# A change to a kernel

A Trainium2 kernel in Tile for eight cores. Each change is traced through the code before it is run; then its result is given, and at the end why.

## The inputs

From the reference program:

~~~python
kernel_name = 'mk_seq_postln_d1_jaxref_r4_a7640d'
_drawn_inputs = setup_float32
def setup_float32(seed: int=0):
    np.random.seed(seed)
    _w = jnp.asarray
    def _L0_attn_setup():
        import jax, jax.numpy as jnp
        import numpy as np
        B, S, D, H = (2, 512, 512, 16)
        HD = D // H
        key = jax.random.key(0)
        kx, kq, kk, kv, ko = jax.random.split(key, 5)
        scale = 1.0 / np.sqrt(D)
        return {'x': jax.random.normal(kx, (B, S, D), dtype=jnp.float32), 'wq': jax.random.normal(kq, (D, D), dtype=jnp.float32) * scale, 'wk': jax.random.normal(kk, (D, D), dtype=jnp.float32) * scale, 'wv': jax.random.normal(kv, (D, D), dtype=jnp.float32) * scale, 'wo': jax.random.normal(ko, (D, D), dtype=jnp.float32) * scale}
    _L0_attn_in = _L0_attn_setup()
    def _L0_ffn_setup():
        import jax, jax.numpy as jnp
        import numpy as np
        RANK = 64
        SCALING = 1.0 / RANK
        TEMPERATURE = 1.0
        key = jax.random.key(0)
        k_x, k_a, k_b, k_w = jax.random.split(key, 4)
        B_, S, D = (4, 512, 512)
        E, R, O = (8, RANK, 512)
        x = jax.random.normal(k_x, (B_, S, D), dtype=jnp.float32)
        A = jax.random.normal(k_a, (E, R, D), dtype=jnp.float32) * (1.0 / np.sqrt(D))
        Bw = jax.random.normal(k_b, (E, O, R), dtype=jnp.float32) * 0.02
        Wr = jax.random.normal(k_w, (E, D), dtype=jnp.float32) * (1.0 / np.sqrt(D))
        br = jnp.zeros((E,), dtype=jnp.float32)
        return {'x': x, 'A': A, 'B': Bw, 'Wr': Wr, 'br': br}
    _L0_ffn_in = _L0_ffn_setup()
    _d = {'L0_attn_x': _L0_attn_in['x'], 'L0_attn_wq': _L0_attn_in['wq'], 'L0_attn_wk': _L0_attn_in['wk'], 'L0_attn_wv': _L0_attn_in['wv'], 'L0_attn_wo': _L0_attn_in['wo'], 'L0_ffn_A': _L0_ffn_in['A'], 'L0_ffn_B': _L0_ffn_in['B'], 'L0_ffn_Wr': _L0_ffn_in['Wr'], 'L0_ffn_br': _L0_ffn_in['br']}
    _x0 = _d['L0_attn_x']
    _d['L0_attn_x'] = jax.random.normal(jax.random.fold_in(jax.random.key(0), 1), (4, 1024, 512), dtype=_x0.dtype)
    del _x0
    return _d
def setup_float32(seed=0):
    import zlib
    import numpy as np
    out = dict(_drawn_inputs(seed))
    spreads = {'L0_ffn_br': (0.0, 0.8)}
    factors = {'L0_ffn_A': 8.0, 'L0_ffn_B': 8.0, 'L0_ffn_Wr': 8.0}
    for name, (base, spread) in spreads.items():
        noise = np.random.default_rng([zlib.crc32(name.encode()), seed]).standard_normal(out[name].shape)
        drawn = base * np.exp(spread * noise) if base else spread * noise
        out[name] = jnp.asarray(drawn.astype(out[name].dtype))
    for name, factor in factors.items():
        out[name] = (out[name] * factor).astype(out[name].dtype)
    return out
def setup_inputs():
    return {k: jnp.asarray(v).astype(jnp.bfloat16) for k, v in setup_float32(0).items()}
~~~

## The kernel

This version passes the check below. Parts that the changes do not touch are left out, as marked.

~~~python
import concourse.bass as bass
import concourse.tile as tile
from concourse import mybir
from concourse.masks import make_identity
from concourse.replica_groups import get_cc_xor_peer_info
BF = mybir.dt.bfloat16
F32 = mybir.dt.float32
U32 = mybir.dt.uint32
ACT = mybir.ActivationFunctionType
OP = mybir.AluOpType
GROUP = [list(range(8))]
NQT = 4
SHIFT = 56.0
Z_MIN, Z_MAX = 1e-25, 1e36
ARMS = 128
PBUFS = 28
PRIO_PV = (27, 27.5, 28, 30)
PRIO_POST = (41, 41.5, 36)
LAT = 0.19
def input_shard_spec():
    return {
        "L0_attn_wo": ("hbm", ("core_a", "core_b")),
        "L0_ffn_A": ("hbm", None, ("core_a", "core_b")),
        "L0_ffn_B": (("core_a", "core_b"), "hbm", None),
    }
def kernel(tc, ins, outs):
    from contextlib import ExitStack
    with ExitStack() as ctx:
        Kernel(tc, ins, outs, ctx).run()
class Op:
    def __init__(self, eng, dur, fn, deps, prio, pool, n, rel):
        self.eng, self.dur, self.fn, self.prio = eng, dur, fn, prio
        self.deps = [(d, LAT) if isinstance(d, Op) else d for d in deps if d is not None]
        self.pool, self.n, self.rel = pool, n, rel
        self.end = None
class Plan:
    def __init__(self):
        self.ops, self.seq = [], 0
    def op(self, eng, dur, fn, deps=(), prio=100, pool=None, n=1, rel=()):
        o = Op(eng, dur, fn, deps, prio, pool, n, rel)
        o.idx = len(self.ops)
        self.ops.append(o)
        return o
# ... lines 44 to 117 left out
class Kernel:
    def __init__(self, tc, ins, outs, ctx):
        self.tc, self.nc, self.ins, self.out = tc, tc.nc, ins, outs[0]
        self.per = ctx.enter_context(tc.sbuf_pool(name="per", bufs=1))
        self.wk = ctx.enter_context(tc.sbuf_pool(name="wk", bufs=4))
        self.pp = ctx.enter_context(tc.sbuf_pool(name="pp", bufs=PBUFS))
        self.ps = ctx.enter_context(tc.psum_pool(name="ps", bufs=3))
        self.pm = ctx.enter_context(tc.psum_pool(name="pm", bufs=2))
        self.plan = Plan()
        self.t = {}
    def load(self):
        nc, per, ins = self.nc, self.per, self.ins
        x = ins["L0_attn_x"]
        w = {n: ins["L0_attn_" + n][:, :].rearrange("(t p) d -> p t d", p=128) for n in ("wq", "wk", "wv")}
        self.xs = per.tile([128, 4, 512], BF, name="xs")
        self.wraw = {n: per.tile([128, 2, 512], BF, name="raw" + n) for n in ("wq", "wk")}
        self.rraw = per.tile([128, 4, 128], BF, name="rraw")
        E = mybir.EngineType
        for arm in self.tc.SwitchCoreId([E.SP, E.Activation], n=ARMS):
            b, h = arm.logical % 8 // 2, arm.logical % 2
            xv = x[b, h * 512 : h * 512 + 512, :].rearrange("(t p) d -> p t d", p=128)
            j, ic = arm.logical % 2, arm.logical % 8 // 2
            cols = slice(ic * 128, ic * 128 + 128)
            nc.sync.dma_start(out=self.xs[:, 0, :], in_=xv[:, 0, :])
            nc.scalar.dma_start(out=self.xs[:, 1, :], in_=xv[:, 1, :])
            nc.sync.dma_start(out=self.wraw["wk"][:, 0, :], in_=w["wk"][:, 0, :])
            nc.scalar.dma_start(out=self.wraw["wq"][:, 0, :], in_=w["wq"][:, 0, :])
            nc.sync.dma_start(out=self.xs[:, 2:4, :], in_=xv[:, 2:4, :])
            for n in ("wk", "wq"):
                nc.sync.dma_start(out=self.wraw[n][:, 1, :], in_=w[n][:, 1, :])
            nc.sync.dma_start(out=self.rraw[:, 0:2, :], in_=w["wv"][:, 2 * j : 2 * j + 2, cols])
            for m, n in ((2, "wk"), (3, "wq")):
                nc.sync.dma_start(out=self.rraw[:, m, :], in_=w[n][:, 2 + j, cols])
        self.zero = per.tile([128, 512], BF, name="zero")
        nc.vector.memset(self.zero[:], 0.0)
        self.ident = per.tile([128, 128], BF, name="ident")
        make_identity(nc, self.ident[:])
        self.lraw = per.tile([128, 3, 2, 128], BF, name="lraw")
        nc.sync.dma_start(out=self.lraw[:, 0], in_=ins["L0_attn_wo"][:, :].rearrange("(t p) j -> p t j", p=128))
        nc.sync.dma_start(out=self.lraw[:, 1], in_=ins["L0_ffn_A"][:, :, :].rearrange("e r d -> (e r) d").rearrange("(t p) j -> p t j", p=128))
        for e in range(2):
            nc.sync.dma_start(out=self.lraw[:, 2, :, e * 64 : e * 64 + 64], in_=ins["L0_ffn_B"][e, :, :].rearrange("(t p) r -> p t r", p=128))
        self.wrs = per.tile([8, 512], BF, name="wrs")
        nc.sync.dma_start(out=self.wrs[:], in_=ins["L0_ffn_Wr"][:, :])
        self.brow = per.tile([1, 8], BF, name="brow")
        nc.sync.dma_start(out=self.brow[:], in_=ins["L0_ffn_br"][:].rearrange("(a e) -> a e", a=1))
        self.br = per.tile([128, 8], BF, name="br")
        nc.sync.dma_start(out=self.br[:], in_=ins["L0_ffn_br"][:].partition_broadcast(128))
        self.xT = [per.tile([128, 4, 256], BF, name=f"xT{i}") for i in range(2)]
        self.wT = {n: [per.tile([128, 4, 128], BF, name=f"{n}T{g}") for g in range(2)] for n in ("wq", "wk")}
        self.rmine = per.tile([128, 4, 128], BF, name="rmine")
        self.rall8 = per.tile([128, 8, 4, 128], BF, name="rall8")
        self.qT = [[per.tile([128, 256], BF, name=f"qT{g}{i}") for i in range(2)] for g in range(4)]
        self.kT = [[per.tile([128, 512], BF, name=f"kT{i}{g}") for g in range(4)] for i in range(2)]
        self.vA = [[per.tile([128, 2, 16, 33], BF, name=f"vA{i}{c}") for c in range(2)] for i in range(2)]
        for c in range(2):
            nc.gpsimd.memset(self.vA[0][c][:, :, :, 32:33], 1.0)
        self.lmine = per.tile([128, 3, 256], BF, name="lmine")
        self.lall = per.tile([128, 8, 3, 256], BF, name="lall")
        self.ones = per.tile([1, 128], BF, name="ones")
        nc.gpsimd.memset(self.ones[:], 1.0)
        self.WrT = per.tile([128, 4, 8], BF, name="WrT")
        self.iota = per.tile([128, 8], F32, name="iota")
        nc.gpsimd.iota(self.iota[:], pattern=[[1, 8]], base=0, channel_multiplier=0, allow_small_or_imprecise_dtypes=True)
        self.mhalf = per.tile([128, 1], F32, name="mhalf")
        nc.gpsimd.memset(self.mhalf[:], -0.5)
        self.rall = per.tile([128, NQT, 16, 1], F32, name="rall")
        self.flag = per.tile([128, 5], F32, name="flag")
        self.flags = per.tile([128, 8], F32, name="flags")
        nc.gpsimd.memset(self.flags[:], 0.0)
        self.flagb = per.tile([128, 2], BF, name="flagb")
        nc.gpsimd.memset(self.flagb[:], 1.0)
        self.flagi = per.tile([1, 1], mybir.dt.int32, name="flagi")
        self.xTF = per.tile([128, 4, 1024], BF, name="xTF")
        self.ao = [per.tile([128, 16, 32], BF, name=f"ao{i}") for i in range(NQT)]
        self.ga = [per.tile([128, 8, 512], BF, name=f"ga{i}") for i in range(NQT)]
    def op(self, *a, **kw):
        return self.plan.op(*a, **kw)
    def psum(self, pool, shape, dt):
        if pool == "m":
            return self.pm.tile(shape, dt, name="m", tag="m")
        return self.ps.tile(shape, dt, name="s", tag="s", offset=0)
    def through_psum(self, pe, shape, dt, cost, evacs, deps, prio, pool="m", parts=1):
        box = []
        def fill(i):
            if i == 0:
                box.append(self.psum(pool, shape, dt))
            pe(*box, *([i] if parts > 1 else []))
        p = first = self.op("P", cost / parts, lambda: fill(0), deps, prio, pool)
        for i in range(1, parts):
            p = self.op("P", cost / parts, (lambda i=i: fill(i)), [p], prio - 0.5)
        outs = [self.op(e, c, (lambda f=f: f(box[0])), [p], prio) for e, c, f in evacs]
        first.rel_ops = [outs[-1]]
        return outs
    def copy(self, eng, out, in_):
        if eng == "A":
            self.nc.scalar.copy(out, in_)
        else:
            self.nc.vector.tensor_copy(out, in_)
    def transposes(self, blocks, evacs, deps, prio, pool="m"):
        n = len(blocks)
        def pe(t):
            for j, b in enumerate(blocks):
                self.nc.tensor.transpose(t[:, j, :], b(), self.ident[:])
        return self.through_psum(pe, [128, n, 128], BF, 0.068 * n, evacs, deps, prio, pool)
    def tx(self, tt, deps, prio, pool="m", eng="V"):
        blocks = [(lambda dc=dc: self.xs[:, tt, dc * 128 : dc * 128 + 128]) for dc in range(4)]
        f = lambda t: self.copy(eng, self.xT[tt // 2][:, :, tt % 2 * 128 : tt % 2 * 128 + 128], t[:])
        return self.transposes(blocks, [(eng, 0.33 if eng == "V" else 0.48, f)], deps, prio, pool)
    def tw(self, n, j, deps, prio, pool="m", eng="V"):
        blocks = [(lambda ic=ic: self.wraw[n][:, j, ic * 128 : ic * 128 + 128]) for ic in range(4)]
        f = lambda t: self.copy(eng, self.wT[n][j][:], t[:])
        return self.transposes(blocks, [(eng, 0.33 if eng == "V" else 0.48, f)], deps, prio, pool)
    def weight(self, n, g, ic):
        if g < 2:
            return self.wT[n][g][:, ic, :]
        return self.rall8[:, 2 * ic + g - 2, 2 if n == "wk" else 3, :]
    def wv(self, ic):
        return self.rall8[:, 2 * ic : 2 * ic + 2, 0:2, :]
    def share(self, mine, every, sem, deps):
        def send():
            cc = self.cc
            inc = cc.remote_dma_broadcast_einops(every, mine, remote_sem=cc.sems[sem], local_sem=cc.sems[14], repeat="R p f -> S p R f")
            cc.wait_inc(cc.sems[sem], inc, acquire=[every])
        return self.op("G", 0.1, send, deps, 1)
    def rest_t(self, deps, prio):
        blocks = [(lambda j=j: self.rraw[:, j, :]) for j in range(4)]
        done = self.transposes(blocks, [("V", 0.33, lambda t: self.copy("V", self.rmine[:], t[:]))], deps, prio)
        return (self.share(self.rmine[:].rearrange("p m f -> p (m f)"), self.rall8[:].rearrange("p r m f -> p r (m f)"), 12, done), 5.0)
    def proj(self, n, g, i, deps, prio, pool="m", eng="V"):
        dst = self.qT[g][i][:] if n == "wq" else self.kT[0][g][:, 256 * i : 256 * i + 256]
        def pe(t, part):
            for ic in (2 * part, 2 * part + 1):
                self.nc.tensor.matmul(t[:], lhsT=self.weight(n, g, ic), rhs=self.xT[i][:, ic, :], start=(ic == 0), stop=(ic == 3))
        f = lambda t: self.copy(eng, dst, t[:])
        return self.through_psum(pe, [128, 256], F32, 0.52, [(eng, 0.33, f)], deps, prio, pool, 2)
    def vproj(self, c, deps, prio):
        def pe(t, part):
            for ic in (part,):
                self.nc.tensor.matmul(
                    t[:],
                    lhsT=self.xT[c // 2][:, ic, c % 2 * 128 : c % 2 * 128 + 128],
                    rhs=self.wv(ic),
                    start=(ic == 0),
                    stop=(ic == 3),
                )
        f = lambda t: self.copy("V", self.vA[0][c // 2][:, c % 2, :, 0:32], t[:].rearrange("p (h d) -> p h d", d=32))
        return self.through_psum(pe, [128, 512], F32, 1.06, [("V", 0.6, f)], deps, prio, parts=4)
    def exchange(self, src, dst, sem, deps):
        def send():
            for arm in self.tc.SwitchCoreId([mybir.EngineType.Pool], n=ARMS):
                to = get_cc_xor_peer_info(arm.logical, 1, node_id_4=arm.node_id_4)
                self.cc.remote_dma(
                    dst, src, remote_sem=self.cc.sems[sem], local_sem=self.cc.sems[13], pid=to.peer_pid, routing_id=to.peer_routing_id, dma_engine_mask=to.peer_dma_mask
                )
        def wait():
            for arm in self.tc.SwitchCoreId([mybir.EngineType.Pool], n=ARMS):
                to = get_cc_xor_peer_info(arm.logical, 1, node_id_4=arm.node_id_4)
                self.cc.wait_inc(self.cc.sems[sem], bin(to.peer_dma_mask).count("1"), acquire=[dst])
        return (self.op("G", 0.1, lambda: (send(), wait()), deps, 1), 2.6)
    def late_t(self, deps, prio):
        blocks = [(lambda m=m, t=t: self.lraw[:, m, t, :]) for m in range(3) for t in range(2)]
        def f(t):
            tv = t[:].rearrange("p (m t) o -> p m (t o)", m=3)
            self.copy("V", self.lmine[:, 0:2, :], tv[:, 0:2, :])
            self.nc.vector.tensor_scalar(out=self.lmine[:, 2, :], in0=tv[:, 2, :], scalar1=1.0 / 64.0, scalar2=None, op0=OP.mult)
        done = self.transposes(blocks, [("V", 0.6, f)], deps, prio)[-1]
        return [(self.share(self.lmine[:].rearrange("p m f -> p (m f)"), self.lall[:].rearrange("p r m f -> p r (m f)"), 4, [done]), 7.5)]
    def late(self, m, j):
        return self.lall[:, 2 * j : 2 * j + 2, m, :]
    def wr_t(self, deps, prio):
        def pe(t):
            for dc in range(4):
                self.nc.tensor.transpose(t[:, dc, :], self.wrs[:, dc * 128 : dc * 128 + 128], self.ident[0:8, 0:8])
        return self.through_psum(pe, [128, 4, 8], BF, 0.15, [("V", 0.1, lambda t: self.copy("V", self.WrT[:], t[:]))], deps, prio)
    def warm(self, n):
        t = self.psum("s", [128, 512], F32)
        for _ in range(n):
            self.nc.tensor.matmul(t[:], lhsT=self.zero[:, 0:128], rhs=self.zero[:], start=True, stop=True)
# ... lines 297 to 310 left out
    def exp(self, q, u):
        qts, g, src, cs = q
        p = self.pp.tile([128, 2, len(cs), 128 * len(qts)], BF, name="p", tag="p")
        self.nc.scalar.activation(p[:], self.s[q][u][:], ACT.Exp, bias=-SHIFT)
        for ci, c in enumerate(cs):
            for j, qt in enumerate(qts):
                for h in range(2):
                    self.P[qt, g, src, c, 2 * u + h] = p[:, h, ci, j * 128 : j * 128 + 128]
    def pv_pe(self, t, qt, g, srcs, heads=range(4)):
        for h in heads:
            for src in srcs:
                for c in range(4):
                    self.nc.tensor.matmul(
                        t[:, h, :],
                        lhsT=self.P[qt, g, src, c, h],
                        rhs=self.vA[src][c // 2][:, c % 2, g * 4 + h, :],
                        start=(src == 0 and c == 0 and h == 0),
                        stop=(src == 1 and c == 3 and h == 3),
                        skip_group_check=True,
                    )
    def pv_norm(self, t, qt, g, h0=0, h1=4):
        nc = self.nc
        z = self.w([128, 4, 1], F32, "z")
        a, b = g * 4 + h0, g * 4 + h1
        r = self.rall[:, qt, a:b, :]
        nc.vector.tensor_scalar(out=z[:, h0:h1], in0=t[:, h0:h1, 32:33], scalar1=1e-30, scalar2=None, op0=OP.max)
        nc.vector.reciprocal(r, z[:, h0:h1])
        nc.vector.tensor_tensor(out=self.ao[qt][:, a:b, :], in0=t[:, h0:h1, 0:32], in1=r.to_broadcast([128, h1 - h0, 32]), op=OP.mult)
    def pv(self, qt, g, deps, prio):
        return self.through_psum(
            lambda t, part: self.pv_pe(t, qt, g, (0, 1), (part,)),
            [128, 4, 33],
            F32,
            0.85,
            [("V", 0.5, lambda t: self.pv_norm(t, qt, g))],
            deps,
            prio,
            parts=4,
        )[0]
    def pv_last(self, qt, g, own, sib, prio):
        box = []
        def first(h):
            if h == 0:
                box.append(self.psum("m", [128, 4, 33], F32))
            self.pv_pe(box[0], qt, g, (0,), [h])
# ... lines 356 to 363 left out
    def all_sent(self):
        cc = self.cc
        cc.wait_inc(
            cc.sems[14],
            2 * self.nc.gpsimd.remote_dma_broadcast_local_sem_inc,
            acquire_for_writing=[self.lmine[:], self.rmine[:]],
            block_collective=True,
        )
        src = [t[:] for t in self.kT[0] + self.vA[0]]
        for arm in self.tc.SwitchCoreId([mybir.EngineType.Pool], n=ARMS):
            to = get_cc_xor_peer_info(arm.logical, 1, node_id_4=arm.node_id_4)
            cc.wait_inc(cc.sems[13], len(src) * bin(to.peer_dma_mask).count("1"), acquire_for_writing=src, block_collective=True)
    def unsafe(self):
        nc, f = self.nc, self.flag
        r = self.rall[:].rearrange("p a b c -> p (a b c)")
        nc.vector.tensor_reduce(out=f[:, 0:1], in_=r, axis=mybir.AxisListType.X, op=OP.max)
        nc.vector.tensor_reduce(out=f[:, 1:2], in_=r, axis=mybir.AxisListType.X, op=OP.min)
        nc.vector.tensor_scalar(out=f[:, 2:3], in0=f[:, 0:1], scalar1=1.0 / Z_MIN, scalar2=None, op0=OP.is_gt)
        nc.vector.tensor_scalar(out=f[:, 3:4], in0=f[:, 1:2], scalar1=1.0 / Z_MAX, scalar2=f[:, 2:3], op0=OP.is_lt, op1=OP.add)
    def send_flags(self):
        cc, sem, nc = self.cc, self.cc.sems[5], self.nc
        for arm in self.tc.SwitchCoreId([mybir.EngineType.Pool], n=ARMS):
            r = arm.logical % 8
            if r:
                to = get_cc_xor_peer_info(arm.logical, r, node_id_4=arm.node_id_4)
                cc.remote_dma(
                    self.flags[:, r : r + 1], self.flag[:, 3:4], remote_sem=sem, pid=to.peer_pid, routing_id=to.peer_routing_id, dma_engine_mask=to.peer_dma_mask
                )
            else:
                nc.gpsimd.tensor_copy(self.flags[:, 0:1], self.flag[:, 3:4])
                cc.wait_inc(sem, self.from_all(arm), acquire=[self.flags[:]])
    def from_all(self, arm):
        masks = [get_cc_xor_peer_info(arm.logical ^ q, q, node_id_4=arm.node_id_4).peer_dma_mask for q in range(1, 8)]
        return sum(bin(m).count("1") for m in masks)
    def any_flag(self):
        nc = self.nc
        nc.vector.tensor_reduce(out=self.flag[:, 4:5], in_=self.flags[:], axis=mybir.AxisListType.X, op=OP.max)
        nc.vector.tensor_copy(self.flagb[:, 0:1], self.flag[:, 4:5])
        t = self.bank(5)
        nc.tensor.matmul(t[0:1, 0:1], lhsT=self.flagb[:, 0:1], rhs=self.flagb[:, 1:2], start=True, stop=True)
        nc.vector.tensor_copy(self.flagi[:], t[0:1, 0:1])
    def gather(self, qb, o):
        ga, cc, sem, nc = self.ga[qb], self.cc, self.cc.sems[qb], self.nc
        ov = self.out[:, :, :].rearrange("a (h t p) d -> t p a h d", p=128, h=2)
        E = mybir.EngineType
        engines = [E.Pool, E.SP] + ([E.Activation] if qb == NQT - 1 else [])
        for arm in self.tc.SwitchCoreId(engines, n=ARMS):
            r = arm.logical % 8
            if r:
                to = get_cc_xor_peer_info(arm.logical, r, node_id_4=arm.node_id_4)
                cc.remote_dma(
                    ga[:, r, :], o[:], remote_sem=sem, pid=to.peer_pid, routing_id=to.peer_routing_id, dma_engine_mask=to.peer_dma_mask
                )
            else:
                nc.sync.dma_start(out=ov[qb, :, 0, 0], in_=o[:])
                inc = self.from_all(arm)
                cc.wait_inc(sem, inc, acquire=[ga[:]])
                q2 = nc.scalar if qb == NQT - 1 else nc.sync
                q2.dma_start(out=ov[qb, :, 0, 1], in_=ga[:, 1, :])
                nc.sync.dma_start(out=ov[qb, :, 1], in_=ga[:, 2:4, :])
                q2.dma_start(out=ov[qb, :, 2], in_=ga[:, 4:6, :])
                nc.sync.dma_start(out=ov[qb, :, 3], in_=ga[:, 6:8, :])
    def w(self, shape, dt, name):
        return self.wk.tile(shape, dt, name=name, tag=name)
    def norm(self, d, y, o, deps, prio, eng="G"):
        nc = self.nc
        st = lambda: d[y + "st"]
        def stats():
            d[y + "st"] = self.w([128, 6], F32, "st")
            d[y + "mv"] = self.w([128, 2], F32, "mv")
            d[y + "rs"] = self.w([128, 2], F32, "rs")
            nc.vector.bn_stats(d[y + "st"][:], d[y][:])
            nc.vector.bn_aggr(d[y + "mv"][:], d[y + "st"][:])
        def rstd():
            rs = d[y + "rs"]
            nc.gpsimd.tensor_scalar(out=rs[:, 0:1], in0=d[y + "mv"][:, 1:2], scalar1=1e-5, scalar2=None, op0=OP.add)
            nc.gpsimd.tensor_tensor(out=rs[:, 1:2], in0=rs[:, 0:1], in1=self.mhalf[:], op=OP.pow)
        def fin():
            d[o] = self.w([128, 512], BF, o)
            (nc.gpsimd if eng == "G" else nc.vector).tensor_scalar(
                out=d[o][:], in0=d[y][:], scalar1=d[y + "mv"][:, 0:1], scalar2=d[y + "rs"][:, 1:2], op0=OP.subtract, op1=OP.mult
            )
        a = self.op("V", 0.85, stats, deps, prio)
        b = self.op("G", 0.8, rstd, [a], prio)
        return self.op(eng, 2.1 if eng == "G" else 0.46, fin, [b], prio)
    def mm4(self, t, lhs, m, start=True, js=range(4), stop=True):
        for j in js:
            rhs = self.WrT[:, j, :] if m is None else self.late(m, j)
            self.nc.tensor.matmul(t[:, :], lhsT=lhs[:, j, :], rhs=rhs, start=(start and j == js[0]), stop=(stop and j == 3))
    def flip(self, d, src, dst, deps, prio):
        def f(t):
            d[dst] = self.w([128, 4, 128], BF, dst)
            self.copy("V", d[dst][:], t[:])
        blocks = [(lambda j=j: d[src][:, j * 128 : j * 128 + 128]) for j in range(4)]
        return self.transposes(blocks, [("V", 0.34, f)], deps, prio)[-1]
    def turn(self, d, qt, js, deps, prio, eng="V"):
        def f(t):
            if js[0] == 0:
                d["aT"] = self.w([128, 4, 128], BF, "aT")
            self.copy(eng, d["aT"][:, js[0] : js[-1] + 1, :], t[:])
        blocks = [(lambda j=j: self.ao[qt][:, 4 * j : 4 * j + 4, :].rearrange("p h d -> p (h d)")) for j in js]
        return self.transposes(blocks, [(eng, 0.08 + 0.065 * len(js), f)], deps, prio)[-1]
    def router_steps(self, d, with_bias):
        nc = self.nc
        def rt1():
            if with_bias:
                d["l"] = self.w([128, 8], F32, "l")[:]
            for n, dt, c in (("mx", F32, 8), ("ix", U32, 8), ("ixf", F32, 1), ("nm", F32, 1), ("e", F32, 8), ("se", F32, 2)):
                d[n] = self.w([128, c], dt, n)
            d["oh"] = self.w([128, 8, 1], F32, "oh")
            if with_bias:
                nc.vector.tensor_tensor(out=d["l"], in0=d["lp"][:], in1=self.br[:], op=OP.add)
            else:
                d["l"] = d["lp0"][:, 0:8]
        def rt2():
            nc.vector.max(d["mx"][:], d["l"])
            nc.vector.tensor_scalar(out=d["nm"][:], in0=d["mx"][:, 0:1], scalar1=-1.0, scalar2=None, op0=OP.mult)
        def rt3():
            nc.vector.max_index(d["ix"][:], d["mx"][:], d["l"])
            nc.vector.tensor_copy(d["ixf"][:], d["ix"][:, 0:1])
        def rte():
            nc.scalar.activation(d["e"][:], d["l"], ACT.Exp, bias=d["nm"][:], accum_out=d["se"][:, 0:1])
        def rt4():
            nc.vector.reciprocal(d["se"][:, 1:2], d["se"][:, 0:1])
            nc.vector.tensor_scalar(
                out=d["oh"][:, :, 0], in0=self.iota[:], scalar1=d["ixf"][:], scalar2=d["se"][:, 1:2], op0=OP.is_equal, op1=OP.mult
            )
        return rt1, rt2, rte, rt3, rt4
    def router(self, d, lg, prio, with_bias):
        rt1, rt2, rte, rt3, rt4 = self.router_steps(d, with_bias)
        l = self.op("V", 0.1 if with_bias else 0.01, rt1, [lg], prio)
        m = self.op("V", 0.3, rt2, [l], prio)
        e = self.op("A", 0.3, rte, [m], -20)
        i = self.op("V", 0.2, rt3, [m], prio)
        oh = self.op("V", 0.3, rt4, [e, i], prio)
        return (l if with_bias else i), e, oh
    def mask(self, d, t, e0, e1):
        if e0 == 0:
            d["hm"] = self.w([128, 512], BF, "hm")
        self.nc.vector.tensor_tensor(
            out=d["hm"][:, e0 * 64 : e1 * 64].rearrange("p (e r) -> p e r", r=64),
            in0=t[:, e0 * 64 : e1 * 64].rearrange("p (e r) -> p e r", r=64),
            in1=d["oh"][:, e0:e1, :].to_broadcast([128, e1 - e0, 64]),
            op=OP.mult,
        )
    def post_body(self, qb, pvs, late, wr, prio):
        nc = self.nc
        d = {}
        at = self.turn(d, qb, range(4), pvs, prio)
        def add1(t):
            d["y"] = self.w([128, 512], F32, "y")
            nc.vector.tensor_tensor(out=d["y"][:], in0=t[:], in1=self.xs[:, qb, :], op=OP.add)
# ... lines 516 to 519 left out
        def lfill():
            d["lp"] = self.psum("m", [128, 8], F32)
            self.mm4(d["lp"][:], d["x1T"], None)
# ... lines 523 to 528 left out
        def add2(t):
            d["y2"] = self.w([128, 512], F32, "y2")
            nc.vector.tensor_tensor(out=d["y2"][:], in0=t[:], in1=d["x1"][:], op=OP.add)
        y2 = self.through_psum(mm("hT", 2), [128, 512], F32, 1.06, [("V", 0.61, add2)], [ht] + late, prio, parts=4)[-1]
        o = self.norm(d, "y2", "o", [y2], prio)
        self.op("G", 0.1, lambda: self.gather(qb, d["o"]), [o], 1)
    def idle(self, n, tail):
        if n <= 0:
            return
        if not tail:
            t = self.psum("m", [128, 256], F32)
        else:
            if not self.idle_tile:
                self.idle_tile.append(self.bank(0))
            t = self.idle_tile[0]
        cols = 512 if tail else 256
        for _ in range(n):
            self.nc.tensor.matmul(t[:], lhsT=self.zero[:, 0:128], rhs=self.zero[:, 0:cols], start=True, stop=True)
    def bank(self, n):
        return self.ps.tile([128, 512], F32, name=f"bank{n}", offset=2048 * n, bufs=1)
    def stage(self, d, key, cost, fn, deps, prio, n):
        def f():
            d[key] = self.bank(n)
            fn(d[key])
        return self.op("P", cost, f, deps, prio)
    def ln_tail(self, d, y, o, dep, prio, cuts):
        nc = self.nc
        def stats():
            d[y + "st"] = self.w([128, 6], F32, "st")
            d[y + "mv"] = self.w([128, 2], F32, "mv")
            d[y + "rs"] = self.w([128, 2], F32, "rs")
            d[o] = self.w([128, 512], BF, o)
            nc.vector.bn_stats(d[y + "st"][:], d[y][:, 0:512])
            nc.vector.bn_aggr(d[y + "mv"][:], d[y + "st"][:])
        def rstd():
            rs = d[y + "rs"]
            nc.gpsimd.tensor_scalar(out=rs[:, 0:1], in0=d[y + "mv"][:, 1:2], scalar1=1e-5, scalar2=None, op0=OP.add)
            nc.gpsimd.tensor_tensor(out=rs[:, 1:2], in0=rs[:, 0:1], in1=self.mhalf[:], op=OP.pow)
        def fin(a, b):
            nc.vector.tensor_scalar(
                out=d[o][:, a:b], in0=d[y][:, a:b], scalar1=d[y + "mv"][:, 0:1], scalar2=d[y + "rs"][:, 1:2], op0=OP.subtract, op1=OP.mult
            )
        a = d["stats"] = self.op("V", 0.85, stats, [dep], prio)
        b = self.op("G", 0.8, rstd, [a], prio)
        r = []
        for c0, c1 in zip(cuts, cuts[1:]):
            r.append(self.op("V", 0.12 + 0.00104 * (c1 - c0), (lambda c0=c0, c1=c1: fin(c0, c1)), [b] + r[-1:], prio))
        return r
    def flip_tail(self, d, src, dst, halves, prio):
        r = []
        for k, dep in enumerate(halves):
            def f(t, k=k):
                if k == 0:
                    d[dst] = self.w([128, 4, 128], BF, dst)
                self.copy("AV"[k], d[dst][:, 2 * k : 2 * k + 2, :], t[:])
            blocks = [(lambda j=j: d[src][:, j * 128 : j * 128 + 128]) for j in (2 * k, 2 * k + 1)]
            r.append(self.transposes(blocks, [("AV"[k], 0.28 if k == 0 else 0.2, f)], [dep] + r[-1:], prio)[-1])
        return r
    def post_tail(self, qb, pvs, free, late, wr, prio, unsafe):
        nc = self.nc
        d = {}
        def y0(t):
            nc.tensor.matmul(t[:, 0:512], lhsT=self.ident[:], rhs=self.xs[:, qb, :], start=True, stop=False)
        at0 = self.turn(d, qb, range(3), pvs[:3], 30)
        ya = self.stage(d, "y", 0.22, y0, [free, at0], 30, 1)
        yb = self.op("P", 0.65, lambda: self.mm4(d["y"], d["aT"], 0, start=False, js=range(3), stop=False), [ya, at0] + late, 30)
        at1 = self.turn(d, qb, [3], pvs[3:] + [at0], prio, "A")
        yb = self.op("P", 0.22, lambda: self.mm4(d["y"], d["aT"], 0, start=False, js=[3]), [yb, at1], prio)
        x1 = self.ln_tail(d, "y", "x1", yb, prio, (0, 256, 512))
        unsafe.deps.append((d["stats"], 0.0))
        def lfill0(t):
            nc.tensor.matmul(t[:, 0:8], lhsT=self.ones[:], rhs=self.brow[:], start=True, stop=False)
        x1t = self.flip_tail(d, "x1", "x1T", x1, prio)
        lg0 = self.stage(d, "lp0", 0.2, lfill0, [yb], prio, 2)
        lg = self.op("P", 0.12, lambda: self.mm4(d["lp0"][:, 0:8], d["x1T"], None, start=False), [lg0] + x1t + wr, prio)
        i, e, oh = self.router(d, lg, prio, False)
        hp = self.stage(d, "hp", 0.87, lambda t: self.mm4(t[:], d["x1T"], 1), [lg] + late, prio, 3)
        hm = [self.op("V", 0.35, lambda: self.mask(d, d["hp"], 0, 4), [hp, oh], prio)]
        hm.append(self.op("V", 0.35, lambda: self.mask(d, d["hp"], 4, 8), hm[:], prio))
        def y20(t):
            nc.tensor.matmul(t[:, 0:512], lhsT=self.ident[:], rhs=d["x1"][:], start=True, stop=False)
        y2a = self.stage(d, "y2", 0.22, y20, [hp], prio, 4)
        ht = self.flip_tail(d, "hm", "hT", hm, prio)
        y2b = self.op("P", 0.87, lambda: self.mm4(d["y2"], d["hT"], 2, start=False), [y2a] + ht, prio)
        o = self.ln_tail(d, "y2", "o", y2b, prio, (0, 512))
        self.op("G", 0.1, lambda: self.gather(qb, d["o"]), o, 1)
        self.op("V", 0.6, self.any_flag, [o[-1], (self.sent_flags, 5.0)], 200)
    def run(self):
        tc = self.tc
        self.idle_tile = []
        self.P, self.s = {}, {}
        self.load()
        E = mybir.EngineType
        first, second = (0, 1), (2, 3)
        quads = []
        for g, src in ((0, 0), (1, 0), (0, 1), (1, 1), (2, 0), (2, 1), (3, 0), (3, 1)):
            quads += [(first, g, src, (0, 1)), (first, g, src, (2, 3))]
        for qt in second:
            quads += [((qt,), g, src, (0, 1, 2, 3)) for g in range(4) for src in range(2)]
        def arrive(t):
            return self.op("D%.2f" % t, t, lambda: None, prio=0)
        X = [arrive(t) for t in (2.6, 3.0, 4.7)]
        WR, WO = (arrive(t) for t in (6.8, 8.6))
        WK, WQ = [arrive(3.5), arrive(5.2)], [arrive(3.9), arrive(5.7)]
        xT = [self.tx(0, [X[0]], 0, "s", "V") + self.tx(1, [X[1]], 0, "s", "A"), None]
        K, Q, KS = {}, {}, {}
        tk, tq = {}, {}
        tk[0] = self.tw("wk", 0, [WK[0]], 1, "m", "V")
        tq[0] = self.tw("wq", 0, [WQ[0]], 2, "m", "A")
        K[0, 0] = self.proj("wk", 0, 0, xT[0] + tk[0], 3, "s", "V")
        Q[0, 0] = self.proj("wq", 0, 0, xT[0] + tq[0], 3, "s", "A")
        xT[1] = self.tx(2, [X[2]], 5) + self.tx(3, [X[2]], 5)
        K[0, 1] = self.proj("wk", 0, 1, xT[1] + tk[0], 6)
        rest = self.rest_t([WR], 8)
        for g in range(1, 4):
# ... lines 644 to 651 left out
        VS = []
# ... lines 653 to 661 left out
        for q in quads:
            qts, g, src, cs = q
            kd = [KS[g]] if src else sum((K[g, c] for c in sorted({c // 2 for c in cs})), [])
            s = self.op("P", 0.46, (lambda q=q: self.scores(q)), kd + Q[g, qts[0] // 2], -10, "s", 2)
            es = [self.op("A", 0.91, (lambda q=q, u=u: self.exp(q, u)), [s], 0) for u in range(2)]
# ... lines 667 to 672 left out
        pvs = {}
        for qt in range(NQT):
            for g in range(4):
                es = of[qt, g]
                if (qt, g) == (3, 3):
                    pvs[qt, g] = self.pv_last(qt, g, es[0], es[1], 5)
                else:
                    pvs[qt, g] = self.pv(qt, g, es[-1] + es[-2] + VS, PRIO_PV[qt])
                for e in es:
                    done[e[0]] = done[e[1]] = pvs[qt, g]
        flat = [e for es in X2 for e in es]
        for k in range(PBUFS, len(flat)):
            flat[k].deps.append((done[flat[k - PBUFS]], LAT))
        for qt in range(NQT):
            mine = [pvs[qt, g] for g in range(4)]
            if qt < NQT - 1:
                self.post_body(qt, mine, late, wr, PRIO_POST[qt])
            else:
                unsafe = self.op("V", 0.6, self.unsafe, mine, 21)
                self.sent_flags = self.op("G", 0.1, self.send_flags, [unsafe], 50)
                self.post_tail(qt, mine, flat[61], late, wr, 20, unsafe)
        shared = self.ga + self.kT[1] + self.vA[1] + [self.lall, self.rall8, self.flags]
        with tc.collective(replica_groups=GROUP, shared_outs=[t[:] for t in shared], sems=15) as self.cc:
            with tc.manual_schedule(engines={E.PE, E.Activation, E.Pool, E.DVE, E.SP}):
                self.warm(5)
                end = self.plan.run({"m": 2, "s": 3}, S, X2, self.idle)
            unsafe = self.nc.values_load(self.flagi[0:1, 0:1], min_val=0, max_val=1 << 20, skip_runtime_bounds_check_because="a count of flags")
            with tc.If(unsafe > 0):
                self.slow()
    def slow(self):
        nc, tc, ins = self.nc, self.tc, self.ins
        kT = self.ga[0][:].rearrange("p (g t) f -> p g (t f)", g=4)
        qT = self.ga[1][:].rearrange("p (g t) f -> p g (t f)", g=4)
        self.vF, self.xF = self.ga[2], self.ga[3]
        xT = self.xTF
        with tc.For_i(0, 4, 1) as b:
            nc.gpsimd.dma_start(
                out=self.xF[:], in_=ins["L0_attn_x"][bass.ds(b, 1), :, :].rearrange("a (t p) d -> p (a t) d", p=128)
            )
            for t in range(8):
                self.slow_flip(xT[:, :, t * 128 : t * 128 + 128], self.xF[:, t, :])
            for dst, n in ((kT, "wk"), (qT, "wq")):
                for g in range(4):
                    for th in range(2):
                        m = self.psum("m", [128, 512], F32)
                        for ic in range(4):
                            nc.tensor.matmul(
                                m[:], lhsT=self.weight(n, g, ic), rhs=xT[:, ic, th * 512 : th * 512 + 512], start=(ic == 0), stop=(ic == 3)
                            )
                        nc.vector.tensor_copy(dst[:, g, th * 512 : th * 512 + 512], m[:])
            for c in range(8):
                m = self.psum("m", [128, 512], F32)
                for ic in range(4):
                    nc.tensor.matmul(
                        m[:], lhsT=xT[:, ic, c * 128 : c * 128 + 128], rhs=self.wv(ic), start=(ic == 0), stop=(ic == 3)
                    )
                nc.vector.tensor_copy(self.vF[:, c, :], m[:])
            with tc.For_i(0, 8, 1) as t:
                self.slow_tile(b, t, kT, qT)
    def slow_flip(self, out, src):
        m = self.psum("m", [128, 4, 128], BF)
        for j in range(4):
            self.nc.tensor.transpose(m[:, j, :], src[:, j * 128 : j * 128 + 128], self.ident[:])
        self.nc.vector.tensor_copy(out, m[:])
    def slow_tile(self, b, t, kT, qT):
        nc, w = self.nc, self.w
        qt = w([128, 4, 128], BF, "aT")
        nc.vector.tensor_copy(qt[:], qT[:, :, bass.ds(t * 128, 128)])
        xo = w([128, 512], BF, "hm")
        nc.vector.tensor_copy(xo[:], self.xF[:, bass.ds(t, 1), :].rearrange("p a d -> p (a d)"))
        at = w([128, 16, 32], BF, "o")
        for h in range(16):
            r0, g = 32 * (h % 4), h // 4
            sc = self.psum("s", [128, 1024], F32)
            for th in range(2):
                nc.tensor.matmul(
                    sc[:, th * 512 : th * 512 + 512],
                    lhsT=qt[r0 : r0 + 32, g, :],
                    rhs=kT[r0 : r0 + 32, g, th * 512 : th * 512 + 512],
                    start=True,
                    stop=True,
                )
            st = w([128, 4], F32, "sst")
            nc.vector.tensor_reduce(out=st[:, 0:1], in_=sc[:], axis=mybir.AxisListType.X, op=OP.max)
            nc.vector.tensor_scalar(out=st[:, 1:2], in0=st[:, 0:1], scalar1=-1.0, scalar2=None, op0=OP.mult)
            p = self.pp.tile([128, 1024], BF, name="p", tag="p")
            nc.scalar.activation(p[:], sc[:], ACT.Exp, bias=st[:, 1:2], accum_out=st[:, 2:3])
            nc.vector.reciprocal(st[:, 3:4], st[:, 2:3])
            pt = self.pp.tile([128, 8, 128], BF, name="p", tag="p")
            m = self.psum("m", [128, 8, 128], BF)
            for c in range(8):
                nc.tensor.transpose(m[:, c, :], p[:, c * 128 : c * 128 + 128], self.ident[:])
            nc.vector.tensor_copy(pt[:], m[:])
            m = self.psum("m", [128, 32], F32)
            for c in range(8):
                nc.tensor.matmul(m[:], lhsT=pt[:, c, :], rhs=self.vF[:, c, h * 32 : h * 32 + 32], start=(c == 0), stop=(c == 7))
            nc.vector.tensor_scalar(out=at[:, h, :], in0=m[:], scalar1=st[:, 3:4], scalar2=None, op0=OP.mult)
        aT = w([128, 4, 128], BF, "x1T")
        self.slow_flip(aT[:], at[:].rearrange("p h d -> p (h d)"))
        x1 = w([128, 512], BF, "x1")
        self.slow_norm(x1, lambda m: self.mm4(m, aT, 0), xo)
        x1T = w([128, 4, 128], BF, "hT")
        self.slow_flip(x1T[:], x1[:])
        d = {}
        d["lp"] = self.psum("m", [128, 8], F32)
        self.mm4(d["lp"], x1T, None)
        for f in self.router_steps(d, True):
            f()
        hp = self.psum("m", [128, 512], F32)
        self.mm4(hp, x1T, 1)
        self.mask(d, hp, 0, 8)
        hT = w([128, 4, 128], BF, "hT")
        self.slow_flip(hT[:], d["hm"][:])
        o = w([128, 512], BF, "o")
        self.slow_norm(o, lambda m: self.mm4(m, hT, 2), x1)
        nc.gpsimd.dma_start(out=self.out[bass.ds(b, 1), bass.ds(t * 128, 128), :].rearrange("a p d -> (a p) d"), in_=o[:])
    def slow_norm(self, out, mm, res):
        nc = self.nc
        m = self.psum("m", [128, 512], F32)
        mm(m)
        y = self.w([128, 512], F32, "y")
        nc.vector.tensor_tensor(out=y[:], in0=m[:], in1=res[:], op=OP.add)
        st, mv, rs = self.w([128, 6], F32, "st"), self.w([128, 2], F32, "mv"), self.w([128, 2], F32, "rs")
        nc.vector.bn_stats(st[:], y[:])
        nc.vector.bn_aggr(mv[:], st[:])
        nc.gpsimd.tensor_scalar(out=rs[:, 0:1], in0=mv[:, 1:2], scalar1=1e-5, scalar2=None, op0=OP.add)
        nc.gpsimd.tensor_tensor(out=rs[:, 1:2], in0=rs[:, 0:1], in1=self.mhalf[:], op=OP.pow)
        nc.vector.tensor_scalar(out=out[:], in0=y[:], scalar1=mv[:, 0:1], scalar2=rs[:, 1:2], op0=OP.subtract, op1=OP.mult)
~~~

## The check

Each version is built for the chip and then run in the instruction-level simulator with its race detector on. The run must end, and the outputs must be finite and agree with the reference within bounds. A version can fail by a data race, a semaphore race, a deadlock, NaN or inf, wrong values, a read of memory that it has not written, or a refusal by the build. The simulator fills memory that was never written with NaN and refuses most reads of bytes that still belong to an earlier tile. Tile gives a tile its slot at its first write; tiles of one tag take their slots in the order in which the code first writes them, while other ready work may be reordered; a deadlock over slots is found when the kernel is built. The race detector takes semaphore waits and drains, with what follows from them, as order. Queue order serves between TensorE's matmuls and transposes, except in the row-tile case below; on another engine it does not order a compute instruction's write after an earlier compute instruction's read, whatever the distance. It also counts as data races, when nothing orders them, two engines on one PSUM bank and 32-partition quadrant, reads included; two matmuls from different row tiles of one tiling mode into one bank and quadrant; and two Pool instructions in which different Q7 cores both read or both write the same 16 partitions, the cores being counted from each operand's start partition. A wait on an engine's compute instruction covers its earlier compute instructions. Most reads of SBUF or PSUM bytes last written under another tensor's name are refused, padding included.

## Change 1, to the kernel above

~~~diff
--- before.py
+++ after.py
@@ -148,6 +148,7 @@
             nc.sync.dma_start(out=self.rraw[:, 0:2, :], in_=w["wv"][:, 2 * j : 2 * j + 2, cols])
             for m, n in ((2, "wk"), (3, "wq")):
                 nc.sync.dma_start(out=self.rraw[:, m, :], in_=w[n][:, 2 + j, cols])
+        nc.scalar.preload_act_table_set("natural_log_exp_and_others")
         self.zero = per.tile([128, 512], BF, name="zero")
         nc.vector.memset(self.zero[:], 0.0)
         self.ident = per.tile([128, 128], BF, name="ident")
@@ -188,9 +189,10 @@
         self.flagb = per.tile([128, 2], BF, name="flagb")
         nc.gpsimd.memset(self.flagb[:], 1.0)
         self.flagi = per.tile([1, 1], mybir.dt.int32, name="flagi")
+        self.xFull = per.tile([128, 8, 512], BF, name="xFull")
         self.xTF = per.tile([128, 4, 1024], BF, name="xTF")
         self.ao = [per.tile([128, 16, 32], BF, name=f"ao{i}") for i in range(NQT)]
-        self.ga = [per.tile([128, 8, 512], BF, name=f"ga{i}") for i in range(NQT)]
+        self.ga = [[per.tile([128, 4, 512], BF, name=f"ga{i}{j}") for j in range(2)] for i in range(NQT)]
     def op(self, *a, **kw):
         return self.plan.op(*a, **kw)
     def psum(self, pool, shape, dt):
@@ -391,9 +393,9 @@
                 )
             else:
                 nc.gpsimd.tensor_copy(self.flags[:, 0:1], self.flag[:, 3:4])
-                cc.wait_inc(sem, self.from_all(arm), acquire=[self.flags[:]])
-    def from_all(self, arm):
-        masks = [get_cc_xor_peer_info(arm.logical ^ q, q, node_id_4=arm.node_id_4).peer_dma_mask for q in range(1, 8)]
+                cc.wait_inc(sem, self.from_ranks(arm), acquire=[self.flags[:]])
+    def from_ranks(self, arm, ranks=range(1, 8)):
+        masks = [get_cc_xor_peer_info(arm.logical ^ q, q, node_id_4=arm.node_id_4).peer_dma_mask for q in ranks]
         return sum(bin(m).count("1") for m in masks)
     def any_flag(self):
         nc = self.nc
@@ -402,27 +404,33 @@
         t = self.bank(5)
         nc.tensor.matmul(t[0:1, 0:1], lhsT=self.flagb[:, 0:1], rhs=self.flagb[:, 1:2], start=True, stop=True)
         nc.vector.tensor_copy(self.flagi[:], t[0:1, 0:1])
-    def gather(self, qb, o):
-        ga, cc, sem, nc = self.ga[qb], self.cc, self.cc.sems[qb], self.nc
-        ov = self.out[:, :, :].rearrange("a (h t p) d -> t p a h d", p=128, h=2)
+    def slot(self, k, far):
+        return self.cc.sems[k + 15 * far if k < NQT else k + far]
+    def gather(self, qb, o, c0=0, c1=512, slot=None):
+        ga, cc, nc = self.ga[qb], self.cc, self.nc
+        slot = qb if slot is None else slot
+        ov = self.out[:, :, :].flatten().rearrange("(r t p d) -> t p r d", r=8, t=NQT, p=128)[qb][:, :, c0:c1]
         E = mybir.EngineType
-        engines = [E.Pool, E.SP] + ([E.Activation] if qb == NQT - 1 else [])
-        for arm in self.tc.SwitchCoreId(engines, n=ARMS):
+        last = qb == NQT - 1
+        for arm in self.tc.SwitchCoreId([E.Pool, E.SP] + ([E.Activation] if last else []), n=ARMS):
             r = arm.logical % 8
             if r:
                 to = get_cc_xor_peer_info(arm.logical, r, node_id_4=arm.node_id_4)
                 cc.remote_dma(
-                    ga[:, r, :], o[:], remote_sem=sem, pid=to.peer_pid, routing_id=to.peer_routing_id, dma_engine_mask=to.peer_dma_mask
+                    ga[r // 4][:, r % 4, c0:c1],
+                    o[:, c0:c1],
+                    remote_sem=self.slot(slot, r // 4),
+                    pid=to.peer_pid,
+                    routing_id=to.peer_routing_id,
+                    dma_engine_mask=to.peer_dma_mask,
                 )
             else:
-                nc.sync.dma_start(out=ov[qb, :, 0, 0], in_=o[:])
-                inc = self.from_all(arm)
-                cc.wait_inc(sem, inc, acquire=[ga[:]])
-                q2 = nc.scalar if qb == NQT - 1 else nc.sync
-                q2.dma_start(out=ov[qb, :, 0, 1], in_=ga[:, 1, :])
-                nc.sync.dma_start(out=ov[qb, :, 1], in_=ga[:, 2:4, :])
-                q2.dma_start(out=ov[qb, :, 2], in_=ga[:, 4:6, :])
-                nc.sync.dma_start(out=ov[qb, :, 3], in_=ga[:, 6:8, :])
+                nc.sync.dma_start(out=ov[:, 0], in_=o[:, c0:c1])
+                for far in range(2):
+                    sem = self.slot(slot, far)
+                    cc.wait_inc(sem, self.from_ranks(arm, range(4 * far or 1, 4 * far + 4)), acquire=[ga[far][:]])
+                    eng = nc.scalar if last and (far + (c0 > 0)) % 2 else nc.sync
+                    eng.dma_start(out=ov[:, 4 * far or 1 : 4 * far + 4], in_=ga[far][:, 0 if far else 1 :, c0:c1])
     def w(self, shape, dt, name):
         return self.wk.tile(shape, dt, name=name, tag=name)
     def norm(self, d, y, o, deps, prio, eng="G"):
@@ -562,14 +570,14 @@
             nc.vector.bn_aggr(d[y + "mv"][:], d[y + "st"][:])
         def rstd():
             rs = d[y + "rs"]
-            nc.gpsimd.tensor_scalar(out=rs[:, 0:1], in0=d[y + "mv"][:, 1:2], scalar1=1e-5, scalar2=None, op0=OP.add)
-            nc.gpsimd.tensor_tensor(out=rs[:, 1:2], in0=rs[:, 0:1], in1=self.mhalf[:], op=OP.pow)
+            nc.scalar.activation(rs[:, 0:1], d[y + "mv"][:, 1:2], ACT.Ln, bias=1e-5)
+            nc.scalar.activation(rs[:, 1:2], rs[:, 0:1], ACT.Exp, scale=-0.5)
         def fin(a, b):
             nc.vector.tensor_scalar(
                 out=d[o][:, a:b], in0=d[y][:, a:b], scalar1=d[y + "mv"][:, 0:1], scalar2=d[y + "rs"][:, 1:2], op0=OP.subtract, op1=OP.mult
             )
         a = d["stats"] = self.op("V", 0.85, stats, [dep], prio)
-        b = self.op("G", 0.8, rstd, [a], prio)
+        b = self.op("A", 0.45, rstd, [a], prio)
         r = []
         for c0, c1 in zip(cuts, cuts[1:]):
             r.append(self.op("V", 0.12 + 0.00104 * (c1 - c0), (lambda c0=c0, c1=c1: fin(c0, c1)), [b] + r[-1:], prio))
@@ -610,8 +618,9 @@
         y2a = self.stage(d, "y2", 0.22, y20, [hp], prio, 4)
         ht = self.flip_tail(d, "hm", "hT", hm, prio)
         y2b = self.op("P", 0.87, lambda: self.mm4(d["y2"], d["hT"], 2, start=False), [y2a] + ht, prio)
-        o = self.ln_tail(d, "y2", "o", y2b, prio, (0, 512))
-        self.op("G", 0.1, lambda: self.gather(qb, d["o"]), o, 1)
+        o = self.ln_tail(d, "y2", "o", y2b, prio, (0, 256, 512))
+        for i in range(2):
+            self.op("G", 0.1, lambda i=i: self.gather(qb, d["o"], 256 * i, 256 * i + 256, (3, 19)[i]), [o[i]], 1)
         self.op("V", 0.6, self.any_flag, [o[-1], (self.sent_flags, 5.0)], 200)
     def run(self):
         tc = self.tc
@@ -691,8 +700,8 @@
                 unsafe = self.op("V", 0.6, self.unsafe, mine, 21)
                 self.sent_flags = self.op("G", 0.1, self.send_flags, [unsafe], 50)
                 self.post_tail(qt, mine, flat[61], late, wr, 20, unsafe)
-        shared = self.ga + self.kT[1] + self.vA[1] + [self.lall, self.rall8, self.flags]
-        with tc.collective(replica_groups=GROUP, shared_outs=[t[:] for t in shared], sems=15) as self.cc:
+        shared = sum(self.ga, []) + self.kT[1] + self.vA[1] + [self.lall, self.rall8, self.flags]
+        with tc.collective(replica_groups=GROUP, shared_outs=[t[:] for t in shared], sems=21) as self.cc:
             with tc.manual_schedule(engines={E.PE, E.Activation, E.Pool, E.DVE, E.SP}):
                 self.warm(5)
                 end = self.plan.run({"m": 2, "s": 3}, S, X2, self.idle)
@@ -701,9 +710,9 @@
                 self.slow()
     def slow(self):
         nc, tc, ins = self.nc, self.tc, self.ins
-        kT = self.ga[0][:].rearrange("p (g t) f -> p g (t f)", g=4)
-        qT = self.ga[1][:].rearrange("p (g t) f -> p g (t f)", g=4)
-        self.vF, self.xF = self.ga[2], self.ga[3]
+        half = lambda i: [t[:].rearrange("p (g t) f -> p g (t f)", g=2) for t in self.ga[i]]
+        kT, qT = half(0), half(1)
+        self.vF, self.xF = self.ga[2], self.xFull
         xT = self.xTF
         with tc.For_i(0, 4, 1) as b:
             nc.gpsimd.dma_start(
@@ -719,14 +728,14 @@
                             nc.tensor.matmul(
                                 m[:], lhsT=self.weight(n, g, ic), rhs=xT[:, ic, th * 512 : th * 512 + 512], start=(ic == 0), stop=(ic == 3)
                             )
-                        nc.vector.tensor_copy(dst[:, g, th * 512 : th * 512 + 512], m[:])
+                        nc.vector.tensor_copy(dst[g // 2][:, g % 2, th * 512 : th * 512 + 512], m[:])
             for c in range(8):
                 m = self.psum("m", [128, 512], F32)
                 for ic in range(4):
                     nc.tensor.matmul(
                         m[:], lhsT=xT[:, ic, c * 128 : c * 128 + 128], rhs=self.wv(ic), start=(ic == 0), stop=(ic == 3)
                     )
-                nc.vector.tensor_copy(self.vF[:, c, :], m[:])
+                nc.vector.tensor_copy(self.vF[c // 4][:, c % 4, :], m[:])
             with tc.For_i(0, 8, 1) as t:
                 self.slow_tile(b, t, kT, qT)
     def slow_flip(self, out, src):
@@ -737,7 +746,8 @@
     def slow_tile(self, b, t, kT, qT):
         nc, w = self.nc, self.w
         qt = w([128, 4, 128], BF, "aT")
-        nc.vector.tensor_copy(qt[:], qT[:, :, bass.ds(t * 128, 128)])
+        for i in range(2):
+            nc.vector.tensor_copy(qt[:, 2 * i : 2 * i + 2, :], qT[i][:, :, bass.ds(t * 128, 128)])
         xo = w([128, 512], BF, "hm")
         nc.vector.tensor_copy(xo[:], self.xF[:, bass.ds(t, 1), :].rearrange("p a d -> p (a d)"))
         at = w([128, 16, 32], BF, "o")
@@ -748,7 +758,7 @@
                 nc.tensor.matmul(
                     sc[:, th * 512 : th * 512 + 512],
                     lhsT=qt[r0 : r0 + 32, g, :],
-                    rhs=kT[r0 : r0 + 32, g, th * 512 : th * 512 + 512],
+                    rhs=kT[g // 2][r0 : r0 + 32, g % 2, th * 512 : th * 512 + 512],
                     start=True,
                     stop=True,
                 )
@@ -765,7 +775,7 @@
             nc.vector.tensor_copy(pt[:], m[:])
             m = self.psum("m", [128, 32], F32)
             for c in range(8):
-                nc.tensor.matmul(m[:], lhsT=pt[:, c, :], rhs=self.vF[:, c, h * 32 : h * 32 + 32], start=(c == 0), stop=(c == 7))
+                nc.tensor.matmul(m[:], lhsT=pt[:, c, :], rhs=self.vF[c // 4][:, c % 4, h * 32 : h * 32 + 32], start=(c == 0), stop=(c == 7))
             nc.vector.tensor_scalar(out=at[:, h, :], in0=m[:], scalar1=st[:, 3:4], scalar2=None, op0=OP.mult)
         aT = w([128, 4, 128], BF, "x1T")
         self.slow_flip(aT[:], at[:].rearrange("p h d -> p (h d)"))
~~~

### Trace

1. The diff, in order.
 - `preload_act_table_set("natural_log_exp_and_others")` is put on the ScalarE queue in `load`.
 - `xFull` [128, 8, 512] BF is a new tile in pool `per`; each `ga[i]` becomes two tiles [128, 4, 512].
 - `from_all` becomes `from_ranks` with a rank range.
 - `gather` gets column bounds, `slot`, two semaphores per call, and a flattened output view.
 - `ln_tail.rstd` moves from Pool to ScalarE (Ln, then Exp).
 - `post_tail` cuts the last norm at 256 and gathers twice, with slots 3 and 19.
 - `shared` flattens `ga`; `sems` goes from 15 to 21.
 - `slow` takes kT, qT and vF from half tiles, and xF from `xFull`.

2. Semaphore indices. `k + 15 * far if k < NQT else k + far`: k = 0 gives 0 and 15; k = 2 gives 2 and 17; k = 3 gives 3 and 18; k = 19 gives 19 and 20. The largest is 20, and `sems=21` allows 0 to 20. The printed other users are 4, 5, 12, 13 and 14. The exchange indices are in left-out lines of `run`; they passed under 15 semaphores, so they are at most 14 and cannot be 15 to 20. No index meets another.

3. Semaphore counts. Could a wait expect the wrong number? Core r sends to core 0 with `remote_sem=self.slot(slot, r // 4)`. Ranks 1, 2, 3 raise the near one, 4 to 7 the far one. The wait uses `range(4 * far or 1, 4 * far + 4)`: far 0 gives 1..3, far 1 gives 4..7, with the same mask arithmetic as before. `send_flags` keeps the default 1..7. Counts agree.

4. Gather addressing. Rank 1 writes `ga[0][:, 1, c0:c1]`, rank 4 `ga[1][:, 0, ...]`, rank 7 `ga[1][:, 3, ...]`. The reads are `ga[0][:, 1:, c0:c1]` to `ov[:, 1:4]` and `ga[1][:, 0:, c0:c1]` to `ov[:, 4:8]`: three and four blocks on both sides. The flattened output has 8·4·128·512 = 2,097,152 elements, equal to 4·1024·512, and r = 2a + h as the old view had it. For the last block ScalarE issues (far 1, c0 0) and (far 0, c0 256); `E.Activation` is in the switch there.

5. Can the two last gathers race? Call one acquires all of `ga[3][far]` while columns 256:512 may still be arriving. Its DMA reads only 0:256, whose remote writes raise semaphores 3 and 18. Columns 256:512 are read after 19 and 20. On the sending side, the first gather reads `o[:, 0:256]` while `fin(256, 512)` writes the other columns: disjoint bytes. The second acquire of the whole tile at most makes Pool wait for the first output DMAs, which depend on nothing later on Pool. Peers send both halves without waiting for core 0 here, so no cycle forms.

6. ScalarE `rstd`. Ln of (var + 1e-5), then Exp with scale −0.5, gives (var + 1e-5)^−0.5. `rs[:, 1:2]` is what `fin` reads as scalar2. Operands are fp32 in SBUF, in the `[128, 1]` form, and the Trainium skill's ScalarE page lists exp and ln in the named set. The second activation reads what the first wrote, and Tile orders it. Variance is non-negative, so Ln has a positive argument. The plan op is moved to "A" with it, so the plan's engine matches.

7. The slow path. `half(0)` yields two views [128, 2, 1024]; writing `dst[g // 2][:, g % 2, ...]` for g = 0, 1, 2, 3 lands in (0,0), (0,1), (1,0), (1,1), and `kT[g // 2][r0.., g % 2, ...]` reads the same. qT's two copies fill `qt[:, 0:2]` and `qt[:, 2:4]`. vF splits c = 3 to (0,3), c = 4 to (1,0), with the same split when read. xF is fully written by the DMA before `slow_flip` and `slow_tile` read it. All bytes have writers.

8. Space. Splitting `ga` changes nothing: 8 × 4,096 = 32,768 bytes per partition. `xFull` adds 8·512·2 = 8,192, with no printed tile shrunk or removed. Does that fit? Sum per partition, padded to 32 bytes.
 - `per` before the change, running total: xs 4,096; raw wk, wq 8,192; rraw 9,216; zero 10,240; ident 10,496; lraw 12,032; wrs 13,056; brow, br 13,120; xT 17,216; wT 21,312; rmine 22,336; rall8 30,528; qT 34,624; kT 42,816; vA (4 × 2,112) 51,264; lmine 52,800; lall 65,088; ones 65,344; WrT, iota, mhalf, rall 65,728; four flag tiles 65,856; xTF 74,048; ao 78,144; ga 110,912.
 - `pp`: a p tile is 2·2·256·2 = 2,048 for paired query tiles and 2·4·128·2 = 2,048 for single ones; 28 × 2,048 = 57,344. Running 168,256.
 - `wk`, four slots for each tag: x1, o, aT, x1T, hT, hm at 1,024 and y, y2 at 2,048 make 10,240, times 4 = 40,960. Running 209,216. Thirteen small tags (st, mv, rs, z, l, mx, ix, ixf, nm, e, se, oh, sst) at 32 bytes, times 4, add 1,664. Total 210,880.

9. Against the limit. The Trainium skill's SBUF page gives trn2 224 KiB active less 16 KiB of descriptor scratch: 229,376 − 16,384 = 212,992 bytes. The old kernel sits 2,112 bytes under it. With `xFull` the total is 219,072, which is 6,080 over. Could slots be shared between tags to absorb this? Without `offset=`, which no SBUF tile here passes, slots are shared only within a tag, and every `per` name is its own tag. `PBUFS` stays 28, and `xTF` stays. The pools are entered once on the same `ExitStack`, so all three are live together. Left-out lines can only add tags to the sum. The remaining uncertainty is whether the builder holds back the whole scratch; the kernel does issue Pool DMAs, which use it.

10. Weighing. Indices, counts, addresses, the math of `rstd` and the slow path all agree. The riskiest access otherwise is the read of `ga[3][far]` columns 0:256 while columns 256:512 are still arriving, closed by the separate slots 3 and 19. The space excess is met at build, before any run, on every schedule. The forecast is a refusal for lack of SBUF, with a pass possible if less scratch is reserved than the skill states.

Verdict before the run: the build refuses it (chance of passing: 30 in 100).

### Result

The version was refused by the build.

~~~text
ValueError: Not enough space for pool "pp" with 56 kb per partition, max_allocated=0 in MemoryType.SB. There was 49.90625 kb per partition left
Pool allocated at kernel.py:145
~~~

## Trying a fix

Steps 8 and 9 found this: `pp` asks 56 kb, 28 slots of 2,048 bytes, and 49.90625 kb was left. The 6.09375 kb shortfall is below the 8 kb that `xFull` adds. The split `ga[3]` idles in `slow`, so `xT` can live there and `xTF` can go.

~~~diff
--- before.py
+++ after.py
@@ -191,5 +191,4 @@
         self.flagi = per.tile([1, 1], mybir.dt.int32, name="flagi")
         self.xFull = per.tile([128, 8, 512], BF, name="xFull")
-        self.xTF = per.tile([128, 4, 1024], BF, name="xTF")
         self.ao = [per.tile([128, 16, 32], BF, name=f"ao{i}") for i in range(NQT)]
         self.ga = [[per.tile([128, 4, 512], BF, name=f"ga{i}{j}") for j in range(2)] for i in range(NQT)]
@@ -714,5 +713,5 @@
         kT, qT = half(0), half(1)
         self.vF, self.xF = self.ga[2], self.xFull
-        xT = self.xTF
+        xT = self.ga[3]
         with tc.For_i(0, 4, 1) as b:
             nc.gpsimd.dma_start(
@@ -720,5 +719,5 @@
             )
             for t in range(8):
-                self.slow_flip(xT[:, :, t * 128 : t * 128 + 128], self.xF[:, t, :])
+                self.slow_flip(xT[t // 4][:, :, t % 4 * 128 : t % 4 * 128 + 128], self.xF[:, t, :])
             for dst, n in ((kT, "wk"), (qT, "wq")):
                 for g in range(4):
@@ -727,5 +726,5 @@
                         for ic in range(4):
                             nc.tensor.matmul(
-                                m[:], lhsT=self.weight(n, g, ic), rhs=xT[:, ic, th * 512 : th * 512 + 512], start=(ic == 0), stop=(ic == 3)
+                                m[:], lhsT=self.weight(n, g, ic), rhs=xT[th][:, ic, :], start=(ic == 0), stop=(ic == 3)
                             )
                         nc.vector.tensor_copy(dst[g // 2][:, g % 2, th * 512 : th * 512 + 512], m[:])
@@ -734,5 +733,5 @@
                 for ic in range(4):
                     nc.tensor.matmul(
-                        m[:], lhsT=xT[:, ic, c * 128 : c * 128 + 128], rhs=self.wv(ic), start=(ic == 0), stop=(ic == 3)
+                        m[:], lhsT=xT[c // 4][:, ic, c % 4 * 128 : c % 4 * 128 + 128], rhs=self.wv(ic), start=(ic == 0), stop=(ic == 3)
                     )
                 nc.vector.tensor_copy(self.vF[c // 4][:, c % 4, :], m[:])
~~~

Removing `xTF` frees 8 kb, so 57.90625 kb stands against the 56 kb of `pp`, the space of the passing kernel. Each half of `ga[3]` holds four blocks of 512 tokens, matching `th`, `t // 4` and `c // 4`. Its writes in `slow` follow the acquires and output reads of both last gathers. What remains is a fault in the split gather or the ScalarE `rstd` that the refusal hid, which looks unlikely. Chance of passing: 85 in 100.

The patched version passed the check.

The run confirms that the patched version builds and passes; it was not run on a chip. The patch cures the shortage: `xTF` is gone, and both gathers of the last block stay. It gives up a separate buffer, since `xT` in `slow` now shares `ga[3]` with the last gather and must follow its acquires and output reads. Whether this input takes the branch into `slow` is not shown, so the new indexing there is not proven.

## Why change 1 failed

The deciding rule is in the message: a pool must fit in what the others leave, and `per`, `wk` and `pp` are entered on one `ExitStack`, so all three hold space together. Before the change, `slow` loaded its input into the single tile `ga[3]`, so no `xFull` was needed and the sum fitted.

On a chip. The build refuses this version, so no program exists and nothing reaches a chip.

The trace in hindsight. The forecast was right. Steps 8 and 9 decided it, by adding `per`, `pp` and `wk` against 212,992.

Step 9, "6,080 over": the message's shortfall is 6,240 bytes. The printed tiles come 160 bytes short of the builder's count, if the whole scratch is held back, and nothing printed says where those go. The total of 210,880 in step 8 and the 2,112 bytes of room in step 9 rest on the same sum of printed tiles, so they may be off by as much.

Step 5, "at most makes Pool wait for the first output DMAs": these `cc.wait_inc` calls lack `block_collective=True`, so they themselves hold no engine, Pool included; this core's later accesses to the acquired buffers wait.

The doubt whether the whole scratch is held back is settled in substance: the space left is within 160 bytes of that assumption. The pass of the patched version bears out the steps on indices, counts and addresses as far as the check ran those lines.

To carry over. When a change adds a persistent tile to a kernel whose pools are all live together, add every pool in bytes per partition against the usable SBUF, and check whether an old buffer of equal size was really dropped.
